# Reordered Pool constant setup, a Newton rsqrt step rebuilt from tensor-tensor operations, and its adjusted semaphore counts

A Trainium2 kernel in raw Bass, reviewed for correctness before it was run.

## The reference

~~~python
import numpy as np
import jax
import jax.numpy as jnp
def _softmax(x, axis=-1):
    return jax.nn.softmax(x, axis=axis)
def _gelu(x):
    return jax.nn.gelu(x, approximate=True)
def _silu(x):
    return jax.nn.silu(x)
def _sigmoid(x):
    return jax.nn.sigmoid(x)
def _layernorm(x, axis=-1, eps=1e-05):
    m = jnp.mean(x, axis=axis, keepdims=True)
    v = jnp.var(x, axis=axis, keepdims=True)
    return (x - m) / jnp.sqrt(v + eps)
def _scatter_add(tgt, idx, src, axis=0):
    return tgt.at[idx].add(src)
def _segment_sum(src, seg, n):
    return jax.ops.segment_sum(src, seg, n)
kernel_name = 'mk_prb_d1_jaxref_r8_260678'
def setup_inputs(seed: int=0):
    np.random.seed(seed)
    _w = jnp.asarray
    def _L0_attn_setup():
        import jax, jax.numpy as jnp
        import numpy as np
        DIM = 128
        HEADS = 16
        DIM_HEAD = 64
        SOFTCLAMP = 50.0
        def _rmsnorm(x, w):
            eps = jnp.finfo(x.dtype).eps
            var = jnp.mean(jnp.square(x), axis=-1, keepdims=True)
            return x * jax.lax.rsqrt(var + eps) * w
        def _head_rmsnorm(x, gamma):
            norm = jnp.linalg.norm(x, axis=-1, keepdims=True)
            normed = x / jnp.maximum(norm, 1e-12)
            scale = (gamma + 1.0) * DIM_HEAD ** 0.5
            return normed * scale[None, :, None, :]
        key = jax.random.key(seed)
        ks = jax.random.split(key, 7)
        b, n = (4, 256)
        di = HEADS * DIM_HEAD
        s = 0.02
        return {'tokens': jax.random.normal(ks[0], (b, n, DIM), dtype=jnp.float32), 'norm_w': jnp.ones((DIM,), dtype=jnp.float32), 'Wq': jax.random.normal(ks[1], (DIM, di), dtype=jnp.float32) * s, 'Wkv': jax.random.normal(ks[2], (DIM, 2 * di), dtype=jnp.float32) * s, 'Wo': jax.random.normal(ks[3], (di, DIM), dtype=jnp.float32) * s, 'q_gamma': jnp.zeros((HEADS, DIM_HEAD), dtype=jnp.float32), 'k_gamma': jnp.zeros((HEADS, DIM_HEAD), dtype=jnp.float32)}
    _L0_attn_in = _L0_attn_setup()
    def _L0_ffn_setup():
        import jax, jax.numpy as jnp
        import numpy as np
        LORA_DIM = 16
        LORA_TOKEN_INDEX = 1
        B, S, D, H = (4, 256, 128, 512)
        key = jax.random.key(seed)
        ks = jax.random.split(key, 6)
        x = jax.random.normal(ks[0], (B, S, D), dtype=jnp.float32)
        W1 = jax.random.normal(ks[1], (H, D), dtype=jnp.float32) * 0.02
        b1 = jnp.zeros((H,), dtype=jnp.float32)
        W2 = jax.random.normal(ks[2], (D, H), dtype=jnp.float32) * 0.02
        b2 = jnp.zeros((D,), dtype=jnp.float32)
        scale = jnp.asarray(0.001, dtype=jnp.float32)
        return {'x': x, 'W1': W1, 'b1': b1, 'W2': W2, 'b2': b2, 'scale': scale}
    _L0_ffn_in = _L0_ffn_setup()
    _d = {'L0_attn_tokens': _L0_attn_in['tokens'], 'L0_attn_norm_w': _L0_attn_in['norm_w'], 'L0_attn_Wq': _L0_attn_in['Wq'], 'L0_attn_Wkv': _L0_attn_in['Wkv'], 'L0_attn_Wo': _L0_attn_in['Wo'], 'L0_attn_q_gamma': _L0_attn_in['q_gamma'], 'L0_attn_k_gamma': _L0_attn_in['k_gamma'], 'L0_ffn_W1': _L0_ffn_in['W1'], 'L0_ffn_b1': _L0_ffn_in['b1'], 'L0_ffn_W2': _L0_ffn_in['W2'], 'L0_ffn_b2': _L0_ffn_in['b2'], 'L0_ffn_scale': _L0_ffn_in['scale']}
    _x0 = _d['L0_attn_tokens']
    _d['L0_attn_tokens'] = jax.random.normal(jax.random.fold_in(jax.random.key(seed), 1), (32, 256, 128), dtype=_x0.dtype)
    del _x0
    return _d
def reference(L0_attn_tokens, L0_attn_norm_w, L0_attn_Wq, L0_attn_Wkv, L0_attn_Wo, L0_attn_q_gamma, L0_attn_k_gamma, L0_ffn_W1, L0_ffn_b1, L0_ffn_W2, L0_ffn_b2, L0_ffn_scale):
    def _L0_attn_ref(tokens, norm_w, Wq, Wkv, Wo, q_gamma, k_gamma):
        import jax, jax.numpy as jnp
        import numpy as np
        DIM = 128
        HEADS = 16
        DIM_HEAD = 64
        SOFTCLAMP = 50.0
        def _rmsnorm(x, w):
            eps = jnp.finfo(x.dtype).eps
            var = jnp.mean(jnp.square(x), axis=-1, keepdims=True)
            return x * jax.lax.rsqrt(var + eps) * w
        def _head_rmsnorm(x, gamma):
            norm = jnp.linalg.norm(x, axis=-1, keepdims=True)
            normed = x / jnp.maximum(norm, 1e-12)
            scale = (gamma + 1.0) * DIM_HEAD ** 0.5
            return normed * scale[None, :, None, :]
        b, n, _ = tokens.shape
        x = _rmsnorm(tokens, norm_w)
        q = x @ Wq
        kv = x @ Wkv
        k, v = jnp.split(kv, 2, axis=-1)
        split = lambda t: t.reshape(b, n, HEADS, DIM_HEAD).transpose(0, 2, 1, 3)
        q, k, v = (split(q), split(k), split(v))
        q = _head_rmsnorm(q, q_gamma)
        k = _head_rmsnorm(k, k_gamma)
        sim = jnp.einsum('bhid,bhjd->bhij', q, k)
        sim = jnp.tanh(sim / SOFTCLAMP) * SOFTCLAMP
        sim = sim * DIM_HEAD ** (-0.5)
        attn = jax.nn.softmax(sim, axis=-1)
        out = jnp.einsum('bhij,bhjd->bhid', attn, v)
        out = out.transpose(0, 2, 1, 3).reshape(b, n, HEADS * DIM_HEAD)
        return out @ Wo
    def _L0_ffn_ref(x, W1, b1, W2, b2, scale):
        import jax, jax.numpy as jnp
        import numpy as np
        LORA_DIM = 16
        LORA_TOKEN_INDEX = 1
        B, S, D, H = (4, 256, 128, 512)
        Bx, Sx, Dx = x.shape
        Hx = W1.shape[0]
        lt = jax.lax.dynamic_slice_in_dim(x, LORA_TOKEN_INDEX, LORA_DIM, axis=1)
        even = lt[:, ::2, :]
        odd = lt[:, 1::2, :]
        m1 = (even[:, :4, :, None] * odd[:, :4, None, :]).reshape(Bx, Hx, Dx)
        m2 = (even[:, 4:, :, None] * odd[:, 4:, None, :]).reshape(Bx, Dx, Hx)
        h = jnp.einsum('bsd,hd->bsh', x, W1) + scale * jnp.einsum('bsd,bhd->bsh', x, m1) + b1
        h = jax.nn.gelu(h, approximate=False)
        out = jnp.einsum('bsh,oh->bso', h, W2) + scale * jnp.einsum('bsh,boh->bso', h, m2) + b2
        return out
    x = L0_attn_tokens
    xn = _layernorm(x, axis=-1)
    x = x + _L0_attn_ref(xn, L0_attn_norm_w, L0_attn_Wq, L0_attn_Wkv, L0_attn_Wo, L0_attn_q_gamma, L0_attn_k_gamma) + _L0_ffn_ref(xn, L0_ffn_W1, L0_ffn_b1, L0_ffn_W2, L0_ffn_b2, L0_ffn_scale)
    return x
_drawn_inputs = setup_inputs
def setup_inputs(seed=0):
    import zlib
    import numpy as np
    out = dict(_drawn_inputs(seed))
    spreads = {'L0_attn_norm_w': (1.0, 0.6),
     'L0_attn_q_gamma': (0.0, 0.8),
     'L0_attn_k_gamma': (0.0, 0.8),
     'L0_ffn_b1': (0.0, 0.322),
     'L0_ffn_b2': (0.0, 0.1)}
    factors = {'L0_attn_Wq': 3.341, 'L0_attn_Wkv': 2.957, 'L0_attn_Wo': 2.948}
    for name, (base, spread) in spreads.items():
        noise = np.random.default_rng([zlib.crc32(name.encode()), seed]).standard_normal(out[name].shape)
        drawn = base * np.exp(spread * noise) if base else spread * noise
        out[name] = jnp.asarray(drawn.astype(out[name].dtype))
    for name, factor in factors.items():
        out[name] = (out[name] * factor).astype(out[name].dtype)
    return out
~~~

## The kernel before

This version failed with a data race:

~~~text
RaceCondition: Single-core race (core 0)
READ(mask1) without proper synchronization with prior op WRITE(mask1) which is Pool instruction #7, but this READ is only synchronized with Pool instructions through #5.
Prior Instruction I-5718 :  PL Memset out=[dt.float32@mask1_set:[[512, 8], [1, 512]]] mode=Const constant=0 
Current Instruction I-5724 :  PL TensorScalarAffineSelect out=[dt.float32@mask1_set:[[512, 8], [1, 512]]] in=[R[Pool_val_1065353216_5725], dt.float32@mask1_set:[[512, 8], [1, 512]]] base=0 pattern=[[-1, 4], [0, 128]] channel_multiplier=1 compare_op=AluOpType.not_equal fill_value=nan  update:S[masks_made]++1
~~~

~~~python
from contextlib import ExitStack
import concourse.bass as bass
from concourse import mybir
F32 = mybir.dt.float32
F32R = mybir.dt.float32r
BF16 = mybir.dt.bfloat16
F16 = mybir.dt.float16
I32 = mybir.dt.int32
ALU = mybir.AluOpType
ACT = mybir.ActivationFunctionType
AX_X = mybir.AxisListType.X
P = 128
HEADS = 16
DH = 64
PAIRS = HEADS // 2
HIDDEN = 512
HC = HIDDEN // P
RANK = 4
SOFTCLAMP = 50.0
LN_EPS = 1e-5
RMS_EPS = 2.0 ** -23
NORM2_MIN = 1e-24
RSQRT_SEED = float(0x5F3759DF)
LIFT = 4.1588830833596715
AUX = [(0, "xT", 0)]
AUX += [(1 + k // 2, "qk", k) for k in range(8)]
AUX += [(5 + k // 2, "v", k) for k in range(4)]
AUX += [(7 + k // 2, "oT", k) for k in range(4)]
AUX += [(9, "sel", 0), (9, "low", 0), (10, "low", 1), (10, "qkT", 0), (11, "qkT", 1), (11, "qkT", 2),
        (12, "qkT", 3), (12, "qkT", 4), (13, "hid", 0), (13, "hid", 1), (14, "qkT", 5), (14, "qkT", 6), (15, "qkT", 7)]
PER_BATCH = {"xT": 1, "qk": 8, "v": 4, "oT": 4, "sel": 1, "low": 2, "qkT": 8, "hid": 2}
STAGE = {"xT": ("front", 1), "qk": ("front", 1), "v": ("front", 1), "qkT": ("front", 1),
         "oT": ("back", -1), "sel": ("attn", 0), "low": ("attn", 0), "hid": ("attn", 0)}
AUX_BANKS = 2
POOL_HEADS = (2, 5, 8, 11, 14)
SCORE_BANK = [h % 3 for h in range(HEADS - 1)] + [1]
SCORE_BACK = [next(d for d in range(1, HEADS) if SCORE_BANK[h - d] == SCORE_BANK[h]) for h in range(HEADS)]
RING = 4
Y_SLOTS = range(9, 15)
class Step:
    def __init__(self, half, odd, stages):
        self.half, self.odd, self.stages = half, odd, stages
    def batch(self, ahead):
        m = self.odd + ahead
        return 2 * self.half + m, m % 2, self.half + m // 2
def stages_of(n, batches):
    out = set()
    if 0 <= n < batches:
        out.add("attn")
    if 0 <= n + 1 < batches:
        out.add("front")
    if 0 <= n + 2 < batches:
        out.add("norm")
    if 0 <= n + 3 < batches:
        out.add("load")
    if 0 <= n - 1 < batches:
        out.add("back")
    return out
def block_kernel(nc, tokens, norm_w, wq, wkv, wo, q_gamma, k_gamma, w1, b1, w2, b2, scale, out):
    batches, seq, dim = tokens.shape
    TT = seq // P
    assert dim == P and TT == 2 and wq.shape[1] == HEADS * DH and w1.shape[0] == HIDDEN and batches % 2 == 0
    QK = 2 * HEADS * DH
    QKV = QK + HEADS * DH
    with ExitStack() as ctx:
        def sb(name, shape, dt=F32):
            return ctx.enter_context(nc.sbuf_tensor(name, shape, dt))
        def sem(name):
            return ctx.enter_context(nc.semaphore(name))
        ps_scores = ctx.enter_context(nc.psum_tensor("ps_scores", [P, 3, 512], F32))
        ps_o = ctx.enter_context(nc.psum_tensor("ps_o", [P, 2, 512], F32))
        ps_aux = ctx.enter_context(nc.psum_tensor("ps_aux", [P, AUX_BANKS, 512], F32))
        ps_y = ctx.enter_context(nc.psum_tensor("ps_y", [P, 512], F32))
        ident = sb("ident", [P, P])
        w_raw = sb("w_raw", [P, QKV])
        w_hi = sb("w_hi", [P, QKV], F32R)
        w_lo = sb("w_lo", [P, QKV], F32R)
        wo_sb = sb("wo_sb", [P, PAIRS, P])
        w1_raw = sb("w1_raw", [P, HC, P])
        w2_raw = sb("w2_raw", [P, HIDDEN])
        w1T = sb("w1T", [P, HC, P])
        w2T = sb("w2T", [P, HC, P])
        nw_col = sb("nw_col", [P, 1])
        g_raw = sb("g_raw", [PAIRS, 2, P])
        g_row = sb("g_row", [PAIRS, P])
        g_col = sb("g_col", [P, PAIRS])
        b1_raw = sb("b1_raw", [HC, P])
        b1_col = sb("b1_col", [P, HC])
        b2_bc = sb("b2_bc", [P, P])
        scale_col = sb("scale_col", [2 * RANK, 1])
        mask1 = sb("mask1", [2 * RANK, RANK, P])
        mask2 = sb("mask2", [2 * RANK, HC, RANK, P // RANK])
        minus_half = sb("minus_half", [P, 4])
        lift_col = sb("lift_col", [P, 1])
        x_in = sb("x_in", [P, 2, TT, P])
        x_res = sb("x_res", [P, 2, TT, P])
        x_b2 = sb("x_b2", [P, TT, P])
        stats = sb("stats", [P, TT, 6])
        mean_var = sb("mean_var", [P, TT, 2])
        var_eps = sb("var_eps", [P, 2, TT])
        rstd = sb("rstd", [P, 2, TT])
        xn = sb("xn", [P, 2, TT, P])
        xh = sb("xh", [P, TT, P])
        xnT = sb("xnT", [P, 2, seq])
        xhT_hi = sb("xhT_hi", [P, seq], F32R)
        xhT_lo = sb("xhT_lo", [P, seq], F32R)
        qk = sb("qk", [P, TT, QK])
        sq = sb("sq", [P, 2, 512])
        norm2 = sb("norm2", [P, TT * 2 * HEADS])
        norm2_safe = sb("norm2_safe", [P, TT * 2 * HEADS])
        rnorm = sb("rnorm", [P, TT * 2 * HEADS])
        newton_a = sb("newton_a", [P, TT * 2 * HEADS])
        newton_b = sb("newton_b", [P, TT * 2 * HEADS])
        qT_hi = sb("qT_hi", [P, 2, PAIRS, seq], F16)
        qT_lo = sb("qT_lo", [P, 2, PAIRS, seq], F16)
        kT_hi = sb("kT_hi", [P, 2, PAIRS, seq], F16)
        kT_lo = sb("kT_lo", [P, 2, PAIRS, seq], F16)
        v_hi = sb("v_hi", [P, 2, TT, HEADS, DH + 1], BF16)
        v_lo = sb("v_lo", [P, 2, TT, HEADS, DH], BF16)
        clamped = sb("clamped", [P, RING, TT * seq])
        probs = sb("probs", [P, RING, TT * seq])
        probs_lo = sb("probs_lo", [P, RING, TT * seq], F16)
        rden = sb("rden", [P, 2, 4])
        o_sb = sb("o_sb", [P, 2, TT, HEADS * DH])
        oT = sb("oT", [P, PAIRS, seq])
        sel_rows = sb("sel_rows", [2 * RANK, 2, P])
        low1 = sb("low1", [2 * RANK, RANK, P])
        low2 = sb("low2", [2 * RANK, HC, RANK, P // RANK])
        w1_eff = sb("w1_eff", [P, HC, P])
        w2_eff = sb("w2_eff", [P, 2, HC, P])
        hid = sb("hid", [P, 2, HC, seq])
        y_sb = sb("y_sb", [P, 2, TT, P])
        consts_loaded = sem("consts_loaded")
        ident_made = sem("ident_made")
        masks_made = sem("masks_made")
        setup_made = sem("setup_made")
        setup_turned = sem("setup_turned")
        x_loaded = [sem(f"x_loaded{i}") for i in range(2)]
        res_loaded = [sem(f"res_loaded{i}") for i in range(2)]
        y_stored = [sem(f"y_stored{i}") for i in range(2)]
        stats_made = sem("stats_made")
        meanvar_made = sem("meanvar_made")
        vareps_made = sem("vareps_made")
        rstd_made = sem("rstd_made")
        xn_made = sem("xn_made")
        sq_made = sem("sq_made")
        norm2_made = sem("norm2_made")
        seed_made = sem("seed_made")
        newton_step = sem("newton_step")
        qk_normed = sem("qk_normed")
        scores_done = sem("scores_done")
        clamp_done = sem("clamp_done")
        probs_done = sem("probs_done")
        lo_by_vector = sem("lo_by_vector")
        lo_by_pool = sem("lo_by_pool")
        attended = sem("attended")
        rden_made = sem("rden_made")
        o_normed = sem("o_normed")
        aux_filled = {k: sem(f"{k}_filled") for k in PER_BATCH}
        xT_hi_made = sem("xT_hi_made")
        xT_split = sem("xT_split")
        qk_copied = sem("qk_copied")
        v_hi_made = sem("v_hi_made")
        v_split = sem("v_split")
        qkT_hi_made = sem("qkT_hi_made")
        qkT_split = sem("qkT_split")
        oT_copied = sem("oT_copied")
        sel_copied = sem("sel_copied")
        low_made = sem("low_made")
        weff_made = sem("weff_made")
        gelu_done = sem("gelu_done")
        y_filled = sem("y_filled")
        xb2_made = sem("xb2_made")
        y_added = sem("y_added")
        AUX_READ = {"xT": (xT_split, 1), "qk": (qk_copied, 1), "v": (v_split, 1), "qkT": (qkT_split, 1),
                    "oT": (oT_copied, 1), "sel": (sel_copied, 1), "low": (weff_made, 1), "hid": (gelu_done, 2)}
        def wait(eng, s, value):
            if isinstance(value, int) and value <= 0:
                return
            eng.wait_ge(s, value)
        def wait_bank(eng, st, index):
            for back in range(1, 3 * len(AUX)):
                i = index - back * AUX_BANKS
                rounds, j = i // len(AUX), i % len(AUX)
                if rounds < -1:
                    return
                _, kind, k = AUX[j]
                stage, ahead = STAGE[kind]
                if rounds == 0 and stage in st.stages or rounds < 0 and stage in st.before:
                    s, per = AUX_READ[kind]
                    wait(eng, s, per * PER_BATCH[kind] * st.batch(ahead + rounds)[0] + per * (k + 1))
                    return
        def aux_tasks(st, slot, kinds):
            for i, (s, kind, k) in enumerate(AUX):
                if s == slot and kind in kinds and STAGE[kind][0] in st.stages:
                    yield i, kind, k
        def head_of(st, slot, lag):
            ahead, head = (0, slot - lag) if slot >= lag else (-1, slot - lag + HEADS)
            there = "attn" if ahead == 0 else "back"
            return (ahead, head) if there in st.stages else None
        def plan(run):
            def straight(n):
                st = Step(n // 2, n % 2, stages_of(n, batches))
                st.before = stages_of(n - 1, batches)
                run(st)
            first, last = 1, batches - 4
            for n in range(-2, first):
                straight(n)
            yield (last - first + 1) // 2
            for n in range(last + 1, batches + 1):
                straight(n)
        def run_all(eng, run):
            for turns in plan(run):
                with eng.Fori(0, turns) as i:
                    for odd in (1, 2):
                        st = Step(i, odd, stages_of(2, batches))
                        st.before = stages_of(2, batches)
                        run(st)
        def vector_count(b, h):
            return (HEADS - len(POOL_HEADS)) * b + len([i for i in range(h + 1) if i not in POOL_HEADS])
        block = ctx.enter_context(nc.Block())
        @block.sync
        def _(sp):
            def x_of(b):
                return tokens[bass.ds(b, 1)].rearrange("o (t p) d -> p (o t) d", p=P)
            sp.dma_start(x_in[:, 0], tokens[0].rearrange("(t p) d -> p t d", p=P)).then_inc(x_loaded[0], 16)
            sp.dma_start(x_in[:, 1], tokens[1].rearrange("(t p) d -> p t d", p=P)).then_inc(x_loaded[1], 16)
            sp.dma_start(nw_col[:], norm_w.rearrange("(p o) -> p o", o=1)).then_inc(consts_loaded, 16)
            sp.dma_start(w_raw[:, 0:HEADS * DH], wq).then_inc(consts_loaded, 16)
            sp.dma_start(w_raw[:, HEADS * DH:QKV], wkv).then_inc(consts_loaded, 16)
            sp.dma_start(g_raw[:, 0], q_gamma.rearrange("(p a) d -> p (a d)", a=2)).then_inc(consts_loaded, 16)
            sp.dma_start(g_raw[:, 1], k_gamma.rearrange("(p a) d -> p (a d)", a=2)).then_inc(consts_loaded, 16)
            sp.dma_start(b1_raw[:], b1.rearrange("(c p) -> c p", p=P)).then_inc(consts_loaded, 16)
            sp.dma_start(b2_bc[:], b2.rearrange("(o d) -> o d", o=1).to_broadcast([P, P])).then_inc(consts_loaded, 16)
            sp.dma_start(scale_col[:], scale.rearrange("(o d) -> o d", o=1).to_broadcast([2 * RANK, 1])).then_inc(consts_loaded, 16)
            sp.dma_start(w1_raw[:], w1.rearrange("(c p) d -> p c d", p=P)).then_inc(consts_loaded, 16)
            sp.dma_start(w2_raw[:], w2).then_inc(consts_loaded, 16)
            sp.dma_start(wo_sb[:], wo.rearrange("(q p) n -> p q n", p=P)).then_inc(consts_loaded, 16)
            def run(st):
                if "load" in st.stages:
                    b, par, _ = st.batch(3)
                    if not (isinstance(b, int) and b < 2):
                        wait(sp, xn_made, b - 1)
                        sp.dma_start(x_in[:, par], x_of(b)).then_inc(x_loaded[par], 16)
                if "attn" in st.stages:
                    b, par, _ = st.batch(0)
                    wait(sp, xb2_made, b - 1)
                    sp.dma_start(x_res[:, par], x_of(b)).then_inc(res_loaded[par], 16)
                if "back" in st.stages:
                    b, par, _ = st.batch(-1)
                    wait(sp, y_added, b + 1)
                    sp.dma_start(out[bass.ds(b, 1)].rearrange("o (t p) d -> p (o t) d", p=P),
                                 y_sb[:, par]).then_inc(y_stored[par], 16)
            run_all(sp, run)
            for par in range(2):
                sp.wait_ge(y_stored[par], 16 * (batches // 2))
        @block.tensor
        def _(pe):
            def mm3(o, hi_l, lo_l, hi_r, lo_r, last=True):
                pe.matmul(o, hi_l, hi_r, start=True, stop=False)
                pe.matmul(o, hi_l, lo_r, start=False, stop=False)
                return pe.matmul(o, lo_l, hi_r, start=False, stop=last)
            pe.wait_ge(consts_loaded, 16 * 11)
            pe.wait_ge(ident_made, 2)
            for c in range(HC):
                pe.transpose(ps_scores[:, 0, c * P:(c + 1) * P], w1_raw[:, c], ident[:])
            for c in range(HC):
                pe.transpose(ps_scores[:, 1, c * P:(c + 1) * P], w2_raw[:, c * P:(c + 1) * P], ident[:])
            pe.wait_ge(setup_made, 2)
            pe.transpose(ps_scores[:, 2, 0:PAIRS], g_row[:], ident[0:PAIRS, 0:PAIRS])
            pe.transpose(ps_scores[:, 2, PAIRS:PAIRS + HC], b1_raw[:], ident[0:HC, 0:HC]).then_inc(setup_turned, 1)
            pe.wait_ge(setup_made, 7)
            def aux(st, i, kind, k):
                wait_bank(pe, st, i)
                bank = ps_aux[:, i % AUX_BANKS, :]
                b, par, _ = st.batch(STAGE[kind][1])
                done = aux_filled[kind]
                if kind == "xT":
                    wait(pe, xn_made, b + 1)
                    for t in range(TT):
                        pe.transpose(bank[:, t * P:(t + 1) * P], xh[:, t], ident[:])
                    for t in range(TT):
                        ins = pe.transpose(bank[:, (TT + t) * P:(TT + t + 1) * P], xn[:, par, t], ident[:])
                elif kind == "qk":
                    t, c = k // 4, k % 4
                    if k == 0:
                        wait(pe, xT_split, b + 1)
                    tok, col = slice(t * P, (t + 1) * P), slice(c * 512, (c + 1) * 512)
                    ins = mm3(bank, xhT_hi[:, tok], xhT_lo[:, tok], w_hi[:, col], w_lo[:, col])
                elif kind == "v":
                    t, c = k // 2, k % 2
                    tok, col = slice(t * P, (t + 1) * P), slice(QK + c * 512, QK + (c + 1) * 512)
                    ins = mm3(bank, xhT_hi[:, tok], xhT_lo[:, tok], w_hi[:, col], w_lo[:, col])
                elif kind == "qkT":
                    if k % 2 == 0:
                        wait(pe, qk_normed, 4 * b + k // 2 + 1)
                    for j in range(2):
                        for t in range(TT):
                            at = j * HEADS * DH + k * P
                            ins = pe.transpose(bank[:, (j * TT + t) * P:(j * TT + t + 1) * P],
                                               qk[:, t, at:at + P], ident[:])
                elif kind == "oT":
                    wait(pe, o_normed, PAIRS * b + 2 * k + 2)
                    for j in range(2):
                        for t in range(TT):
                            at = (2 * k + j) * P
                            ins = pe.transpose(bank[:, (j * TT + t) * P:(j * TT + t + 1) * P],
                                               o_sb[:, par, t, at:at + P], ident[:])
                elif kind == "sel":
                    pe.matmul(bank[0:2 * RANK, 0:P], ident[:, 1:4 * RANK:2], xn[:, par, 0], start=True, stop=True)
                    ins = pe.matmul(bank[0:2 * RANK, P:2 * P], ident[:, 2:4 * RANK + 1:2], xn[:, par, 0],
                                    start=True, stop=True)
                elif kind == "low":
                    wait(pe, low_made, 2 * b + k + 1)
                    rows = low1[:].rearrange("p a b -> p (a b)") if k == 0 else low2[:].rearrange("p a b c -> p (a b c)")
                    ins = pe.matmul(bank, sel_rows[:, 1, :], rows, start=True, stop=True)
                elif kind == "hid":
                    if k == 0:
                        wait(pe, weff_made, 2 * b + 1)
                    for j in range(2):
                        ins = pe.matmul(bank[:, j * seq:(j + 1) * seq], w1_eff[:, 2 * k + j], xnT[:, par],
                                        start=True, stop=True)
                ins.then_inc(done, 1)
            def scores(st, h):
                b, par, _ = st.batch(0)
                pair, rows = h // 2, slice(DH * (h % 2), DH * (h % 2) + DH)
                if h % 2 == 0:
                    wait(pe, qkT_split, PAIRS * b + pair + 1)
                wait(pe, clamp_done, HEADS * b + h + 1 - SCORE_BACK[h])
                for t in range(TT):
                    keys = slice(t * P, (t + 1) * P)
                    ins = mm3(ps_scores[:, SCORE_BANK[h], t * seq:(t + 1) * seq],
                              kT_hi[rows, par, pair, keys], kT_lo[rows, par, pair, keys],
                              qT_hi[rows, par, pair], qT_lo[rows, par, pair])
                ins.then_inc(scores_done, 1)
            def values(st, ahead, h):
                b, par, _ = st.batch(ahead)
                pair = h // 2
                if h == 0:
                    wait(pe, v_split, 4 * b + 4)
                if h in POOL_HEADS:
                    wait(pe, lo_by_pool, len(POOL_HEADS) * b + POOL_HEADS.index(h) + 1)
                else:
                    wait(pe, lo_by_vector, vector_count(b, h))
                if h % 2 == 0:
                    wait(pe, o_normed, PAIRS * b + pair - 1)
                buf = h % RING
                hi = probs[:, buf].bitcast(BF16)[:, 1::2]
                for t in range(TT):
                    at = (t * 2 + h % 2) * (DH + 1)
                    full = ps_o[:, pair % 2, at:at + DH + 1]
                    for u in range(TT):
                        col = slice(u * seq + t * P, u * seq + (t + 1) * P)
                        pe.matmul(full, hi[:, col], v_hi[:, par, u, h], start=(u == 0), stop=False)
                        pe.matmul(full[:, 0:DH], hi[:, col], v_lo[:, par, u, h], start=False, stop=False)
                        ins = pe.matmul(full, probs_lo[:, buf, col], v_hi[:, par, u, h],
                                        start=False, stop=(u == TT - 1))
                ins.then_inc(attended, 1)
            def result(st, part):
                b, par, _ = st.batch(-1)
                n = PAIRS + HC
                for j in range(4 * part, 4 * part + 4):
                    t, i = j // n, j % n
                    o = ps_y[:, t * P:(t + 1) * P]
                    if j == 0:
                        wait(pe, y_added, b)
                    if t == 0 and i < PAIRS and i % 2 == 0:
                        wait(pe, oT_copied, 4 * b + i // 2 + 1)
                    if i < PAIRS:
                        ins = pe.matmul(o, oT[:, i, t * P:(t + 1) * P], wo_sb[:, i], start=(i == 0), stop=False)
                    else:
                        c = i - PAIRS
                        ins = pe.matmul(o, hid[:, par, c, t * P:(t + 1) * P], w2_eff[:, par, c],
                                        start=False, stop=(c == HC - 1))
                if part == 2 * n // 4 - 1:
                    ins.then_inc(y_filled, 1)
            def run(st):
                for s in range(HEADS):
                    if "attn" in st.stages:
                        scores(st, s)
                    for i, kind, k in aux_tasks(st, s, PER_BATCH):
                        aux(st, i, kind, k)
                    late = head_of(st, s, 2)
                    if late:
                        values(st, *late)
                    if "back" in st.stages and s in Y_SLOTS:
                        result(st, s - Y_SLOTS[0])
            run_all(pe, run)
        @block.scalar
        def _(act):
            def run(st):
                for s in range(HEADS):
                    if "attn" in st.stages:
                        b, par, _ = st.batch(0)
                        buf = s % RING
                        wait(act, scores_done, HEADS * b + s + 1)
                        wait(act, probs_done, HEADS * b + s + 1 - RING)
                        nc.scalar.activation(clamped[:, buf], ps_scores[:, SCORE_BANK[s]], ACT.Tanh).then_inc(clamp_done, 1)
                    late = head_of(st, s, 1)
                    if late:
                        ahead, h = late
                        b, par, _ = st.batch(ahead)
                        buf = h % RING
                        wait(act, clamp_done, HEADS * b + h + 1)
                        wait(act, attended, HEADS * b + h + 1 - RING)
                        nc.scalar.activation(probs[:, buf], clamped[:, buf], ACT.Exp, bias=lift_col[:, 0:1],
                                             scale=SOFTCLAMP * DH ** -0.5).then_inc(probs_done, 1)
                    for i, kind, k in aux_tasks(st, s, ("xT", "qk", "v", "oT", "qkT", "hid")):
                        b, par, _ = st.batch(STAGE[kind][1])
                        bank = ps_aux[:, i % AUX_BANKS, :]
                        act.wait_ge(aux_filled[kind], PER_BATCH[kind] * b + k + 1)
                        if kind == "xT":
                            nc.scalar.copy(xnT[:, par], bank[:, seq:2 * seq])
                            nc.scalar.copy(xhT_hi[:], bank[:, 0:seq]).then_inc(xT_hi_made, 1)
                        elif kind == "qk":
                            if k == 0:
                                wait(act, aux_filled["qkT"], PAIRS * b)
                            t, c = k // 4, k % 4
                            nc.scalar.copy(qk[:, t, c * 512:(c + 1) * 512], bank).then_inc(qk_copied, 1)
                        elif kind == "v":
                            if k == 0:
                                wait(act, attended, HEADS * (b - 1))
                            t, c = k // 2, k % 2
                            nc.scalar.copy(v_hi[:, par, t, 8 * c:8 * c + 8, 0:DH],
                                           bank.rearrange("p (h d) -> p h d", d=DH)).then_inc(v_hi_made, 1)
                        elif kind == "oT":
                            nc.scalar.copy(oT[:, 2 * k:2 * k + 2], bank.rearrange("p (j t) -> p j t", j=2))\
                                .then_inc(oT_copied, 1)
                        elif kind == "qkT":
                            nc.scalar.activation(qT_hi[:, par, k], bank[:, 0:seq], ACT.Copy, scale=g_col[:, k:k + 1])
                            nc.scalar.copy(kT_hi[:, par, k], bank[:, seq:2 * seq]).then_inc(qkT_hi_made, 1)
                        elif kind == "hid":
                            for j in range(2):
                                c = 2 * k + j
                                nc.scalar.activation(hid[:, par, c], bank[:, j * seq:(j + 1) * seq], ACT.Gelu,
                                                     bias=b1_col[:, c:c + 1]).then_inc(gelu_done, 1)
            act.wait_ge(setup_made, 7)
            run_all(act, run)
        @block.vector
        def _(dve):
            v = nc.vector
            v.memset(v_hi[:, :, :, :, DH:DH + 1], 1.0)
            v.memset(lift_col[:], LIFT)
            dve.wait_ge(consts_loaded, 16 * 11)
            v.tensor_scalar(g_raw[:], g_raw[:], 1.0, None, ALU.add).then_inc(setup_made, 1)
            dve.wait_ge(setup_made, 1)
            v.scalar_tensor_tensor(g_row[:], g_raw[:, 0], DH / SOFTCLAMP, g_raw[:, 1],
                                   ALU.mult, ALU.mult).then_inc(setup_made, 1)
            v.tensor_scalar(w_raw[:], w_raw[:], nw_col[:, 0:1], None, ALU.mult).then_inc(setup_made, 1)
            dve.wait_ge(setup_made, 3)
            v.tensor_copy(w_hi[:], w_raw[:]).then_inc(setup_made, 1)
            dve.wait_ge(setup_made, 4)
            v.tensor_tensor(w_lo[:], w_raw[:], w_hi[:].bitcast(F32), ALU.subtract).then_inc(setup_made, 1)
            dve.wait_ge(setup_turned, 1)
            v.tensor_copy(g_col[:], ps_scores[:, 2, 0:PAIRS])
            v.tensor_copy(b1_col[:], ps_scores[:, 2, PAIRS:PAIRS + HC])
            v.tensor_copy(w1T[:].rearrange("p a b -> p (a b)"), ps_scores[:, 0]).then_inc(setup_made, 1)
            v.tensor_copy(w2T[:].rearrange("p a b -> p (a b)"), ps_scores[:, 1]).then_inc(setup_made, 1)
            dve.wait_ge(masks_made, 2)
            m1, m2 = mask1[:].rearrange("p a b -> p (a b)"), mask2[:].rearrange("p a b c -> p (a b c)")
            v.tensor_scalar(m1, m1, scale_col[:, 0:1], None, ALU.mult).then_inc(setup_made, 1)
            v.tensor_scalar(m2, m2, scale_col[:, 0:1], None, ALU.mult).then_inc(setup_made, 1)
            dve.wait_ge(setup_made, 9)
            def norm_stats(st):
                b, par, half = st.batch(2)
                dve.wait_ge(x_loaded[par], 16 * (half + 1))
                for t in range(TT):
                    v.bn_stats(stats[:, t], x_in[:, par, t]).then_inc(stats_made, 1)
            def norm_var(st):
                b, par, _ = st.batch(2)
                dve.wait_ge(stats_made, 2 * b + 2)
                for t in range(TT):
                    v.bn_aggr(mean_var[:, t], stats[:, t]).then_inc(meanvar_made, 1)
            def norm_eps(st):
                b, par, _ = st.batch(2)
                dve.wait_ge(meanvar_made, 2 * b + 2)
                v.tensor_scalar(var_eps[:, 0], mean_var[:, :, 1], LN_EPS, None, ALU.add).then_inc(vareps_made, 1)
                v.tensor_scalar(var_eps[:, 1], mean_var[:, :, 1], 1.0 + RMS_EPS, RMS_EPS * LN_EPS,
                                ALU.mult, ALU.add).then_inc(vareps_made, 1)
            def norm_apply(st):
                b, par, _ = st.batch(2)
                dve.wait_ge(rstd_made, b + 1)
                wait(dve, aux_filled["xT"], b)
                wait(dve, aux_filled["sel"], b - 1)
                for j in range(2):
                    for t in range(TT):
                        o = xn[:, par, t] if j == 0 else xh[:, t]
                        ins = v.tensor_scalar(o, x_in[:, par, t], mean_var[:, t, 0:1], rstd[:, j, t:t + 1],
                                              ALU.subtract, ALU.mult)
                ins.then_inc(xn_made, 1)
            def xT_lo(st, bank):
                b, _, _ = st.batch(1)
                dve.wait_ge(xT_hi_made, b + 1)
                v.tensor_tensor(xhT_lo[:], bank[:, 0:seq], xhT_hi[:].bitcast(F32), ALU.subtract).then_inc(xT_split, 1)
            def sum_squares(st, k):
                b, _, _ = st.batch(1)
                dve.wait_ge(sq_made, 8 * b + k + 1)
                v.tensor_reduce(norm2[:, 8 * k:8 * k + 8], sq[:, k % 2].rearrange("p (h d) -> p h d", d=DH),
                                AX_X, ALU.add).then_inc(norm2_made, 1)
            def rsqrt_safe(st):
                b, _, _ = st.batch(1)
                dve.wait_ge(norm2_made, 8 * b + 8)
                v.tensor_scalar(norm2_safe[:], norm2[:], NORM2_MIN, None, ALU.max).then_inc(seed_made, 1)
            def rsqrt_seed(st):
                b, _, _ = st.batch(1)
                dve.wait_ge(seed_made, 2 * b + 1)
                wait(dve, qk_normed, 4 * b)
                v.tensor_scalar(rnorm[:].bitcast(I32), norm2_safe[:].bitcast(I32), -0.5, RSQRT_SEED,
                                ALU.mult, ALU.add).then_inc(seed_made, 1)
            def normalise(st, c):
                b, _, _ = st.batch(1)
                if c == 0:
                    dve.wait_ge(newton_step, 12 * b + 12)
                    dve.wait_ge(sq_made, 8 * b + 8)
                part = qk[:].rearrange("p t (j n) -> p (t j) n", j=2)[:, :, c * 4 * DH:(c + 1) * 4 * DH]\
                    .rearrange("p a (h d) -> p a h d", d=DH)
                r = rnorm[:].rearrange("p (a h) -> p a h", h=HEADS)[:, :, 4 * c:4 * c + 4]
                v.tensor_tensor(part, part, r.unsqueeze(3).to_broadcast([P, 2 * TT, 4, DH]), ALU.mult)\
                    .then_inc(qk_normed, 1)
            def lo_part(st, ahead, h):
                b, _, _ = st.batch(ahead)
                buf = h % RING
                dve.wait_ge(probs_done, HEADS * b + h + 1)
                v.tensor_tensor(probs_lo[:, buf], probs[:, buf], probs[:, buf].bitcast(BF16)[:, 1::2], ALU.subtract)\
                    .then_inc(lo_by_vector, 1)
            def divide(st, ahead, pair):
                b, par, _ = st.batch(ahead)
                got = ps_o[:, pair % 2, 0:4 * (DH + 1)].rearrange("p (a d) -> p a d", d=DH + 1)
                dve.wait_ge(attended, HEADS * b + 2 * pair + 2)
                v.reciprocal(rden[:, pair % 2], got[:, :, DH]).then_inc(rden_made, 1)
                dve.wait_ge(rden_made, PAIRS * b + pair + 1)
                if pair == 0:
                    wait(dve, aux_filled["oT"], 4 * (b - 1))
                v.tensor_tensor(o_sb[:, par, :, pair * P:(pair + 1) * P].rearrange("p t (j d) -> p t j d", d=DH),
                                got[:, :, 0:DH].rearrange("p (t j) d -> p t j d", j=2),
                                rden[:, pair % 2].rearrange("p (t j) -> p t j", j=2).unsqueeze(3)
                                .to_broadcast([P, TT, 2, DH]), ALU.mult).then_inc(o_normed, 1)
            def result(st):
                b, par, half = st.batch(-1)
                dve.wait_ge(y_filled, b + 1)
                dve.wait_ge(xb2_made, b + 1)
                wait(dve, y_stored[par], 16 * half)
                v.tensor_tensor(y_sb[:, par].rearrange("p t d -> p (t d)"), ps_y[:, 0:seq],
                                x_b2[:].rearrange("p t d -> p (t d)"), ALU.add).then_inc(y_added, 1)
            def aux(st, i, kind, k):
                b, par, _ = st.batch(STAGE[kind][1])
                bank = ps_aux[:, i % AUX_BANKS, :]
                if kind == "xT":
                    xT_lo(st, bank)
                elif kind == "v":
                    dve.wait_ge(v_hi_made, 4 * b + k + 1)
                    t, c = k // 2, k % 2
                    v.tensor_tensor(v_lo[:, par, t, 8 * c:8 * c + 8], bank.rearrange("p (h d) -> p h d", d=DH),
                                    v_hi[:, par, t, 8 * c:8 * c + 8, 0:DH], ALU.subtract).then_inc(v_split, 1)
                elif kind == "qkT":
                    dve.wait_ge(qkT_hi_made, PAIRS * b + k + 1)
                    v.scalar_tensor_tensor(qT_lo[:, par, k], bank[:, 0:seq], g_col[:, k:k + 1], qT_hi[:, par, k],
                                           ALU.mult, ALU.subtract)
                    v.tensor_tensor(kT_lo[:, par, k], bank[:, seq:2 * seq], kT_hi[:, par, k], ALU.subtract)\
                        .then_inc(qkT_split, 1)
                elif kind == "sel":
                    dve.wait_ge(aux_filled["sel"], b + 1)
                    wait(dve, aux_filled["low"], 2 * b)
                    v.tensor_copy(sel_rows[:].rearrange("p a b -> p (a b)"), bank[0:2 * RANK, 0:2 * P])\
                        .then_inc(sel_copied, 1)
                    dve.wait_ge(sel_copied, b + 1)
                    even = sel_rows[:, 0]
                    v.tensor_tensor(low1[:], even.unsqueeze(1).to_broadcast([2 * RANK, RANK, P]), mask1[:], ALU.mult)\
                        .then_inc(low_made, 1)
                    v.tensor_tensor(low2[:], even.rearrange("p (o t) -> p t o", t=HC).unsqueeze(2)
                                    .to_broadcast([2 * RANK, HC, RANK, P // RANK]), mask2[:], ALU.mult)\
                        .then_inc(low_made, 1)
                elif kind == "low":
                    dve.wait_ge(aux_filled["low"], 2 * b + k + 1)
                    if k == 1:
                        wait(dve, y_filled, b - 1)
                    o, base = (w1_eff[:], w1T) if k == 0 else (w2_eff[:, par], w2T)
                    v.tensor_tensor(o, bank.rearrange("p (c n) -> p c n", c=HC), base[:], ALU.add)\
                        .then_inc(weff_made, 1)
            def run(st):
                for s in range(HEADS):
                    late = head_of(st, s, 1)
                    if late and late[1] not in POOL_HEADS:
                        lo_part(st, *late)
                    late = head_of(st, s, 3)
                    if late and late[1] % 2 == 1:
                        divide(st, late[0], late[1] // 2)
                    for i, kind, k in aux_tasks(st, s, ("xT", "v", "qkT", "sel", "low")):
                        aux(st, i, kind, k)
                    if "front" in st.stages:
                        if 2 <= s < 6:
                            sum_squares(st, 2 * s - 4)
                            sum_squares(st, 2 * s - 3)
                        if s == 6:
                            rsqrt_safe(st)
                            rsqrt_seed(st)
                        if 9 <= s < 13:
                            normalise(st, s - 9)
                    if "norm" in st.stages:
                        if s == 10:
                            norm_stats(st)
                        if s == 11:
                            norm_var(st)
                            norm_eps(st)
                        if s == 14:
                            norm_apply(st)
                    if "back" in st.stages and s == HEADS - 1:
                        result(st)
            run_all(dve, run)
        @block.gpsimd
        def _(pool):
            g = nc.gpsimd
            g.memset(ident[:], 0.0).then_inc(ident_made, 1)
            g.memset(minus_half[:], -0.5)
            g.memset(mask1[:], 0.0)
            g.memset(mask2[:], 0.0)
            pool.wait_ge(ident_made, 1)
            g.affine_select(out=ident[:], in_=ident[:], compare_op=ALU.not_equal, fill=1.0, base=0,
                            pattern=[[-1, P]], channel_multiplier=1).then_inc(ident_made, 1)
            g.affine_select(out=mask1[:], in_=mask1[:], compare_op=ALU.not_equal, fill=1.0, base=0,
                            pattern=[[-1, RANK], [0, P]], channel_multiplier=1).then_inc(masks_made, 1)
            g.affine_select(out=mask2[:], in_=mask2[:], compare_op=ALU.not_equal, fill=1.0, base=-RANK,
                            pattern=[[0, HC], [-1, RANK], [0, P // RANK]], channel_multiplier=1)\
                .then_inc(masks_made, 1)
            def square(st, k):
                b, _, _ = st.batch(1)
                t, c = k // 4, k % 4
                part = qk[:, t, c * 512:(c + 1) * 512]
                pool.wait_ge(qk_copied, 8 * b + k + 1)
                wait(pool, norm2_made, 8 * b + k - 1)
                g.tensor_tensor(sq[:, k % 2], part, part, ALU.mult).then_inc(sq_made, 1)
            def newton(st, turn):
                b, _, _ = st.batch(1)
                if turn == 0:
                    pool.wait_ge(seed_made, 2 * b + 2)
                n = 12 * b + 4 * turn
                def after(k):
                    wait(pool, newton_step, n + k)
                after(0)
                g.tensor_tensor(newton_a[:], rnorm[:], rnorm[:], ALU.mult).then_inc(newton_step, 1)
                after(1)
                g.tensor_tensor(newton_b[:], newton_a[:], norm2_safe[:], ALU.mult).then_inc(newton_step, 1)
                after(2)
                g.tensor_scalar(newton_a[:], newton_b[:], -0.5, 1.5, ALU.mult, ALU.add).then_inc(newton_step, 1)
                after(3)
                g.tensor_tensor(rnorm[:], rnorm[:], newton_a[:], ALU.mult).then_inc(newton_step, 1)
            def run(st):
                for s in range(HEADS):
                    late = head_of(st, s, 1)
                    if late and late[1] in POOL_HEADS:
                        ahead, h = late
                        b, _, _ = st.batch(ahead)
                        buf = h % RING
                        pool.wait_ge(probs_done, HEADS * b + h + 1)
                        g.tensor_tensor(probs_lo[:, buf], probs[:, buf], probs[:, buf].bitcast(BF16)[:, 1::2],
                                        ALU.subtract).then_inc(lo_by_pool, 1)
                    if "front" in st.stages:
                        if 1 <= s < 5:
                            square(st, 2 * s - 2)
                            square(st, 2 * s - 1)
                        if 6 <= s < 9:
                            newton(st, s - 6)
                    if "back" in st.stages and s == 9:
                        b, par, half = st.batch(-1)
                        pool.wait_ge(res_loaded[par], 16 * (half + 1))
                        wait(pool, y_added, b)
                        g.tensor_tensor(x_b2[:], x_res[:, par], b2_bc[:].unsqueeze(1).to_broadcast([P, TT, P]),
                                        ALU.add).then_inc(xb2_made, 1)
                    if "norm" in st.stages and s == 12:
                        b, _, _ = st.batch(2)
                        pool.wait_ge(vareps_made, 2 * b + 2)
                        wait(pool, xn_made, b)
                        g.tensor_tensor(rstd[:].rearrange("p a b -> p (a b)"),
                                        var_eps[:].rearrange("p a b -> p (a b)"), minus_half[:], ALU.pow)\
                            .then_inc(rstd_made, 1)
            pool.wait_ge(consts_loaded, 16 * 11)
            run_all(pool, run)
_INS = ["L0_attn_tokens", "L0_attn_norm_w", "L0_attn_Wq", "L0_attn_Wkv", "L0_attn_Wo", "L0_attn_q_gamma",
        "L0_attn_k_gamma", "L0_ffn_W1", "L0_ffn_b1", "L0_ffn_W2", "L0_ffn_b2", "L0_ffn_scale"]
def kernel(**inputs):
    import numpy as _np
    import concourse.bacc as _bacc
    from concourse import mybir as _mybir
    from concourse.bass_utils import run_bass_kernel_spmd as _run
    nc = _bacc.Bacc("TRN2", target_bir_lowering=False, num_devices=1)
    arrays, args = {}, []
    for name in _INS:
        a = _np.ascontiguousarray(inputs[name])
        if a.ndim == 0:
            a = a.reshape(1)
        arrays[f"in_{name}_dram"] = a
        args.append(nc.dram_tensor(f"in_{name}_dram", a.shape, _mybir.dt.from_np(a.dtype), kind="ExternalInput").ap())
    shape = tuple(inputs["L0_attn_tokens"].shape)
    out = nc.dram_tensor("out_0_dram", shape, _mybir.dt.float32, kind="ExternalOutput").ap()
    block_kernel(nc, *args, out)
    r = _run(nc, [arrays], core_ids=[0])
    return r.results[0]["out_0_dram"]
~~~

## The change

The Pool setup now clears or fills every constant tile before the memset that signals `ident_made`, so one wait covers all of them before the three `affine_select` calls. The reciprocal-square-root refinement on Pool uses only tensor-tensor operations. Vector prepares `minus_half_norm2` once per batch, and a constant tile `newton_c` supplies 1.5. `seed_made` therefore counts three increments per batch instead of two. A small memset into `scratch` is placed between the statistics wait and `bn_aggr`.

~~~diff
--- before.py
+++ after.py
@@ -91,8 +91,10 @@
         mask1 = sb("mask1", [2 * RANK, RANK, P])
         mask2 = sb("mask2", [2 * RANK, HC, RANK, P // RANK])
         minus_half = sb("minus_half", [P, 4])
         lift_col = sb("lift_col", [P, 1])
+        scratch = sb("scratch", [P, 1])
+        newton_c = sb("newton_c", [P, TT * 2 * HEADS])
         x_in = sb("x_in", [P, 2, TT, P])
         x_res = sb("x_res", [P, 2, TT, P])
         x_b2 = sb("x_b2", [P, TT, P])
         stats = sb("stats", [P, TT, 6])
@@ -107,8 +109,9 @@
         qk = sb("qk", [P, TT, QK])
         sq = sb("sq", [P, 2, 512])
         norm2 = sb("norm2", [P, TT * 2 * HEADS])
         norm2_safe = sb("norm2_safe", [P, TT * 2 * HEADS])
+        minus_half_norm2 = sb("minus_half_norm2", [P, TT * 2 * HEADS])
         rnorm = sb("rnorm", [P, TT * 2 * HEADS])
         newton_a = sb("newton_a", [P, TT * 2 * HEADS])
         newton_b = sb("newton_b", [P, TT * 2 * HEADS])
         qT_hi = sb("qT_hi", [P, 2, PAIRS, seq], F16)
@@ -468,8 +471,9 @@
                     v.bn_stats(stats[:, t], x_in[:, par, t]).then_inc(stats_made, 1)
             def norm_var(st):
                 b, par, _ = st.batch(2)
                 dve.wait_ge(stats_made, 2 * b + 2)
+                v.memset(scratch[:], 0.0)
                 for t in range(TT):
                     v.bn_aggr(mean_var[:, t], stats[:, t]).then_inc(meanvar_made, 1)
             def norm_eps(st):
                 b, par, _ = st.batch(2)
@@ -502,10 +506,11 @@
                 dve.wait_ge(norm2_made, 8 * b + 8)
                 v.tensor_scalar(norm2_safe[:], norm2[:], NORM2_MIN, None, ALU.max).then_inc(seed_made, 1)
             def rsqrt_seed(st):
                 b, _, _ = st.batch(1)
-                dve.wait_ge(seed_made, 2 * b + 1)
+                dve.wait_ge(seed_made, 3 * b + 1)
                 wait(dve, qk_normed, 4 * b)
+                v.tensor_scalar(minus_half_norm2[:], norm2_safe[:], -0.5, None, ALU.mult).then_inc(seed_made, 1)
                 v.tensor_scalar(rnorm[:].bitcast(I32), norm2_safe[:].bitcast(I32), -0.5, RSQRT_SEED,
                                 ALU.mult, ALU.add).then_inc(seed_made, 1)
             def normalise(st, c):
                 b, _, _ = st.batch(1)
@@ -609,12 +614,13 @@
             run_all(dve, run)
         @block.gpsimd
         def _(pool):
             g = nc.gpsimd
-            g.memset(ident[:], 0.0).then_inc(ident_made, 1)
             g.memset(minus_half[:], -0.5)
+            g.memset(newton_c[:], 1.5)
             g.memset(mask1[:], 0.0)
             g.memset(mask2[:], 0.0)
+            g.memset(ident[:], 0.0).then_inc(ident_made, 1)
             pool.wait_ge(ident_made, 1)
             g.affine_select(out=ident[:], in_=ident[:], compare_op=ALU.not_equal, fill=1.0, base=0,
                             pattern=[[-1, P]], channel_multiplier=1).then_inc(ident_made, 1)
             g.affine_select(out=mask1[:], in_=mask1[:], compare_op=ALU.not_equal, fill=1.0, base=0,
@@ -631,18 +637,18 @@
                 g.tensor_tensor(sq[:, k % 2], part, part, ALU.mult).then_inc(sq_made, 1)
             def newton(st, turn):
                 b, _, _ = st.batch(1)
                 if turn == 0:
-                    pool.wait_ge(seed_made, 2 * b + 2)
+                    pool.wait_ge(seed_made, 3 * b + 3)
                 n = 12 * b + 4 * turn
                 def after(k):
                     wait(pool, newton_step, n + k)
                 after(0)
                 g.tensor_tensor(newton_a[:], rnorm[:], rnorm[:], ALU.mult).then_inc(newton_step, 1)
                 after(1)
-                g.tensor_tensor(newton_b[:], newton_a[:], norm2_safe[:], ALU.mult).then_inc(newton_step, 1)
+                g.tensor_tensor(newton_b[:], newton_a[:], minus_half_norm2[:], ALU.mult).then_inc(newton_step, 1)
                 after(2)
-                g.tensor_scalar(newton_a[:], newton_b[:], -0.5, 1.5, ALU.mult, ALU.add).then_inc(newton_step, 1)
+                g.tensor_tensor(newton_a[:], newton_b[:], newton_c[:], ALU.add).then_inc(newton_step, 1)
                 after(3)
                 g.tensor_tensor(rnorm[:], rnorm[:], newton_a[:], ALU.mult).then_inc(newton_step, 1)
             def run(st):
                 for s in range(HEADS):
~~~

## The check

The check is the build for the chip, then a run in the instruction-level simulator with its race detector on. The run must end, and the outputs must be finite and agree with the reference within bounds. The ways it can end:

A. it passes
B. a data race: two accesses to the same memory (SBUF, PSUM or DRAM) that nothing orders, a PSUM bank conflict among them
C. a semaphore race: a wait that different increments can meet, or an increment or clear that is not ordered with a wait and can change what the wait sees
D. deadlock or hang: instructions wait on each other for ever, whether the build finds the cycle, the simulator stops, or the run times out
E. NaN or inf turns up in an output or on the way
F. wrong values: finite, but they differ from the reference by more than the check allows
G. a read of memory that was never written or still holds another tile's data, or an access out of bounds
H. the build refuses the kernel: no space, an operand or instruction that the hardware rules do not allow, or a check of the builder such as low-precision accumulation
I. the chip stops the program with an error

## The review, before the run

**Pool setup.** The reported race was `mask1`, written after the memset that signalled `ident_made`. The message counts synchronisation as a prefix of Pool's instructions ("through #5"). The order is now `minus_half`, `newton_c`, `mask1`, `mask2`, then `ident` with the increment. `pool.wait_ge(ident_made, 1)` therefore covers all five memsets before any `affine_select`. It also covers the later Pool reads of `minus_half` (pow) and `newton_c`. PE waits for `ident_made` 2 and Vector for `masks_made` 2, and both totals are reached.

**seed_made.** All increments come from Vector: one in `rsqrt_safe` and two in `rsqrt_seed`, so 3 per batch. Vector waits for `3 * b + 1` after its first increment, and Pool waits for `3 * b + 3`. For b=0 these are 1 and 3, for b=31 they are 94 and 96. No old `2 * b` wait on this semaphore remains.

**minus_half_norm2.** Vector writes it and Pool reads it in three turns. Before the next batch's write, Vector has passed `dve.wait_ge(newton_step, 12 * b + 12)` in `normalise`, so Pool's reads are finished. `rnorm` has the same guard plus `wait(dve, qk_normed, 4 * b)` for Vector's own reads.

**newton.** There are four increments per turn and three turns, so 12 per batch. Every step waits for the one before, which orders read-after-write and reuse of `newton_a` and `newton_b` on Pool. Algebra: y²·(−0.5x) + 1.5, then times y, as before. From about 3% seed error, three turns reach fp32 rounding.

**scratch.** Only Vector writes it and nothing reads it. Between two batches Vector waits on its own later increments. The following `bn_aggr` stays behind the `stats_made` wait in queue order.

**Space.** SBUF totals about 207,000 bytes per partition with the 516 new bytes. The Trainium skill's SBUF page leaves about 208 KiB (212,992). PSUM use is 3+2+2+1 banks, all eight.

**Main pipeline, now reached.**
- `ps_aux`: `wait_bank` finds the last user of the same bank that really ran. Index 0 in the loop looks back to `qkT` 6. At n=32, `oT` 0 and 1 look back to `hid` 0 and 1. When ACT and Vector both read a bank, Vector waits for ACT and its own increment releases the bank.
- `ps_scores`: `SCORE_BACK` gives 4 for heads 0 and 2, and 2 for heads 1 and 15, matching the bank list.
- `ps_o`: PE waits for `PAIRS * b + pair - 1`, so pair−2 has been divided.
- `probs` ring of 4: ACT waits for `attended` of head h−4, and PE had waited for its low part.
- `xn`, `xh`, `x_in`, `y_sb` and `o_sb` each have a wait on the last reader at the right distance.
- Accumulation groups in one bank run one after another, so a later start flag does not damage an open sum.
- DMA semaphores: `consts_loaded` has 11 increments of 16 and is only awaited in full. `x_loaded`, `res_loaded` and `y_stored` have one transfer in flight per parity.
- Slot order was traced for PE, ACT, Vector and Pool at slots 0–3, 6 and 9–15. No engine waits for a later slot of one that waits for it.

**Numerics.** The folded layernorm+RMS variance, the gamma factor 64/50, the exp scale 6.25 and both LoRA index maps match the reference. `probs_lo` stays safe in fp16.

**Least trusted place.** `result` on PE reads `hid` and `w2_eff` with no direct wait. The order comes from `wait_bank`. `qkT` 5 and 6 wait for `gelu_done`, `qkT` 1 waits for `weff_made`, and at n=31/32 `hid` 0 and `oT` 0 and 1 replace them. Each case closes. The race detector's first stop was in setup, so this report says nothing about the loop's many orders.

Chances: A 79%, B 8%, C 1%, D 3%, E 1%, F 5%, G 1%, H 1%, I 1%.

Forecast: A.

## The result

The version passed the check.

## Why

**What the earlier try decides.** The failed run stopped in Pool's setup: the `affine_select` on `mask1` was "only synchronized with Pool instructions through #5", and the `mask1` memset was #7. In the old order, `ident`, `minus_half` and `mask1` stand as three successive memsets, which fits #5, #6 and #7. So `ident_made` covered the `ident` memset and nothing after it.

The new order ends with `g.memset(ident[:], 0.0).then_inc(ident_made, 1)`. The unchanged `pool.wait_ge(ident_made, 1)` now covers `mask1` and `mask2` too. No other wait stands between their memsets and their selects. Had `mask2` stayed below `ident`, the same report would be expected for `mask2` (not run).

**`seed_made`.** It gains three increments a batch: one in `rsqrt_safe`, two in `rsqrt_seed`. Pool's `pool.wait_ge(seed_made, 3 * b + 3)` needs all three, so `minus_half_norm2` and `rnorm` are both finished.
- With the old `2 * b + 2`, Pool at b=0 could pass at 2, before the `rnorm` seed is written.
- With the old `2 * b + 1` on Vector, b=1 would wait for 3. Batch 0 alone has already supplied that, so nothing would order the new `norm2_safe` with its read.

Neither slip was run.

**Reuse of `minus_half_norm2`.** Vector writes it once per batch and Pool reads it in three turns. `dve.wait_ge(newton_step, 12 * b + 12)` in `normalise` comes before Vector's next write. Three turns of four increments make exactly 12, and the change keeps four instructions per turn.

**The Newton values.** The old form was b = y²·x, then b·(−0.5) + 1.5. The new form is b = y²·(−0.5x), then b + 1.5. Scaling by −0.5 is exact for normal numbers, and `NORM2_MIN` keeps x at 1e-24 or more, so the two forms agree up to how the old pair of operations rounded. A slip such as keeping `norm2_safe` as the multiplier would give y²·x + 1.5, which does not converge to the reciprocal root (not run).

**`scratch`.** Only Vector writes it and nothing reads it. The `bn_aggr` increments come after the memset, and `dve.wait_ge(meanvar_made, 2 * b + 2)` waits for them before the next batch reaches the memset again.

**Space.** The printed shapes add up to 206,928 bytes per partition, before any alignment. That is below the 212,992 the review cites.

**The pipeline.** Apart from these counts, none of its printed waits changed. The place watched most is `result` on PE, which reads `hid` and `w2_eff` with no wait of its own. With `qkT` present, index 27 (`qkT` 5) looks back to 25 (`hid` 0), 28 to 26, and 21 to 19 (`low` 1). At n=31 there is no `qkT`. There `hid` 0 looks back to `low` 1, and at n=32 `oT` 0 and 1 look back to `hid` 0 and 1. Taking one `qkT` out of `AUX` or changing `AUX_BANKS` could remove that cover (not run).

**What the evidence leaves open.** The earlier run stopped in setup, so it does not show whether the old main loop would have passed. Several things changed together. Moving the `ident` memset explains the end of the printed race, but no run separates the Newton rewrite or the `scratch` memset. Nothing shown tells whether either was needed.

## On a chip

The pass does not settle accuracy on silicon for `Exp`, `Tanh` and `Gelu`: the Trainium skill's page "ScalarE: Activation LUTs" reports up to 165 ULP measured for exp, and nothing shown says whether the simulator reproduces that. Nothing shown covers Pool's `ALU.pow` in hardware, or the fp32-to-int32 rounding of the `rnorm` seed, though three Newton turns leave the seed room.

## The review in hindsight

The forecast was right. The deciding step was reading "through #5" as a prefix of Pool's program and then checking that every memset now stands ahead of the increment: "`pool.wait_ge(ident_made, 1)` therefore covers all five memsets before any `affine_select`."

The second useful step was counting `seed_made` at both ends, b=0 and b=31, and confirming that no `2 * b` wait on it was left.

There is one real gap. The review says slot order was traced for "slots 0–3, 6 and 9–15". Slots 7 and 8 hold two of the three Newton turns and the `oT` fills, and slots 4 and 5 hold `qk` and `v` fills with `sum_squares` or `square` work. The deadlock suspicion was therefore not closed there, and the pass closed it instead. The review did not say why those slots could be left out. Its caution that the old report "says nothing about the loop's many orders" was sound, and keeping 8% on B fits it.

## What to carry to other kernels

Among the compute instructions of one engine, the race detector counts an increment as covering those up to the one that carries it, not those after it; when one wait must cover several such writes, check that the increment sits on the last of them or on a later compute instruction of that engine. This does not extend in general to DMAs issued from one queue, whose completions need not be in order, or to an increment on a nop with no covering wait or drain before it. When a change adds an increment per trip, recount every wait on that semaphore at the first two trips, because a stale multiplier can be met by an earlier trip's increments. A race report names the first place the detector stopped, so the code behind it still has to be traced.
